# A change to a kernel

A Trainium2 kernel in Tile for eight cores. Each change is traced through the code before it is run; then its result is given, and at the end why.

## The inputs

From the reference program:

~~~python
kernel_name = 'mk_seq_preln_d1_jaxref_r8_66da82'
_drawn_inputs = setup_float32
def setup_float32(seed: int=0):
    np.random.seed(seed)
    _w = jnp.asarray
    def _L0_attn_setup():
        import jax, jax.numpy as jnp
        import numpy as np
        key = jax.random.key(0)
        ks = jax.random.split(key, 6)
        Bsz, S, H, N = (4, 512, 128, 32)
        return {'x': jax.random.normal(ks[0], (Bsz, S, H), jnp.float32), 'A': jax.random.normal(ks[1], (N, N), jnp.float32) * 0.01, 'Bm': jax.random.normal(ks[2], (N, N), jnp.float32) * 0.01, 'C': jax.random.normal(ks[3], (H, N), jnp.float32) * 0.01, 'D': jnp.full((H,), 0.01, jnp.float32), 'W_in': jax.random.normal(ks[4], (N, H), jnp.float32) / np.sqrt(H).astype(np.float32), 'b_in': jnp.zeros((N,), jnp.float32)}
    _L0_attn_in = _L0_attn_setup()
    def _L0_ffn_setup():
        import jax, jax.numpy as jnp
        import numpy as np
        D_MODEL = 128
        NUM_EXPERTS = 8
        HIDDEN = 512
        TOP_K = 2
        key = jax.random.key(0)
        ks = jax.random.split(key, 6)
        x = jax.random.normal(ks[0], (2, 128, D_MODEL), dtype=jnp.float32)
        gate_w = jax.random.normal(ks[1], (NUM_EXPERTS, D_MODEL), dtype=jnp.float32) * (1.0 / np.sqrt(D_MODEL))
        w1 = jax.random.normal(ks[2], (NUM_EXPERTS, HIDDEN, D_MODEL), dtype=jnp.float32) * (1.0 / np.sqrt(D_MODEL))
        b1 = jax.random.normal(ks[3], (NUM_EXPERTS, HIDDEN), dtype=jnp.float32) * 0.01
        w2 = jax.random.normal(ks[4], (NUM_EXPERTS, D_MODEL, HIDDEN), dtype=jnp.float32) * (1.0 / np.sqrt(HIDDEN))
        b2 = jax.random.normal(ks[5], (NUM_EXPERTS, D_MODEL), dtype=jnp.float32) * 0.01
        return {'x': x, 'gate_w': gate_w, 'w1': w1, 'b1': b1, 'w2': w2, 'b2': b2}
    _L0_ffn_in = _L0_ffn_setup()
    _d = {'L0_attn_x': _L0_attn_in['x'], 'L0_attn_A': _L0_attn_in['A'], 'L0_attn_Bm': _L0_attn_in['Bm'], 'L0_attn_C': _L0_attn_in['C'], 'L0_attn_D': _L0_attn_in['D'], 'L0_attn_W_in': _L0_attn_in['W_in'], 'L0_attn_b_in': _L0_attn_in['b_in'], 'L0_ffn_gate_w': _L0_ffn_in['gate_w'], 'L0_ffn_w1': _L0_ffn_in['w1'], 'L0_ffn_b1': _L0_ffn_in['b1'], 'L0_ffn_w2': _L0_ffn_in['w2'], 'L0_ffn_b2': _L0_ffn_in['b2']}
    _x0 = _d['L0_attn_x']
    _d['L0_attn_x'] = jax.random.normal(jax.random.fold_in(jax.random.key(0), 1), (16, 256, 128), dtype=_x0.dtype)
    del _x0
    return _d
def setup_float32(seed=0):
    import zlib
    import numpy as np
    out = dict(_drawn_inputs(seed))
    spreads = {'L0_attn_D': (0.009999999776482582, 0.6), 'L0_attn_b_in': (0.0, 0.8)}
    factors = {'L0_attn_A': 8.0,
     'L0_attn_Bm': 3.528,
     'L0_attn_C': 3.329,
     'L0_attn_W_in': 3.179,
     'L0_ffn_b1': 8.0,
     'L0_ffn_b2': 8.0}
    for name, (base, spread) in spreads.items():
        noise = np.random.default_rng([zlib.crc32(name.encode()), seed]).standard_normal(out[name].shape)
        drawn = base * np.exp(spread * noise) if base else spread * noise
        out[name] = jnp.asarray(drawn.astype(out[name].dtype))
    for name, factor in factors.items():
        out[name] = (out[name] * factor).astype(out[name].dtype)
    return out
def setup_inputs():
    return {k: jnp.asarray(v).astype(jnp.bfloat16) for k, v in setup_float32(0).items()}
~~~

## The kernel

This version passes the check below.

~~~python
import concourse.bass as bass
from concourse import mybir
from concourse.masks import make_identity
from concourse.libnrt import (
    PhysicalAddress,
    get_dma_mask_from_physical,
    logical_to_physical_core_id,
)
CORES = ("core_a", "core_b", "hbm")
BF = mybir.dt.bfloat16
F32 = mybir.dt.float32
ACTF = mybir.ActivationFunctionType
ALU = mybir.AluOpType
POOL = mybir.EngineType.Pool
ORDERED = {mybir.EngineType.PE, mybir.EngineType.Activation, mybir.EngineType.DVE, mybir.EngineType.Pool}
EPS = 1e-5
def input_shard_spec():
    return {"L0_attn_x": (CORES, None, None)}
def kernel(tc, ins, outs):
    nc = tc.nc
    V, S, T, G = nc.vector, nc.scalar, nc.tensor, nc.gpsimd
    x_in = ins["L0_attn_x"]
    out = outs[0]
    x_view = x_in.rearrange("s (c j) d -> (s c) j d", j=4)
    out_view = out.rearrange("(r s) (c j) d -> (s c) r j d", s=2, j=4)
    groups = [list(range(8))]
    with (
        tc.tile_pool(name="const", bufs=1) as cp,
        tc.tile_pool(name="work", bufs=1) as wp,
        tc.tile_pool(name="hs", bufs=3) as hp,
        tc.tile_pool(name="ps", bufs=1, space=bass.MemoryType.PSUM) as pp,
    ):
        x = cp.tile([128, 4, 128], BF, name="x")
        XR = cp.tile([128, 512], BF, name="XR")
        W1T = cp.tile([128, 8, 512], BF, name="W1T")
        W2T = cp.tile([128, 4, 8, 128], BF, name="W2T")
        PA = wp.tile([32, 2, 32], BF, name="PA")
        wi = cp.tile([32, 128], BF, name="wi")
        bm = cp.tile([32, 32], BF, name="bm")
        bi = cp.tile([32, 1], BF, name="bi")
        cn = cp.tile([128, 32], BF, name="cn")
        gn = cp.tile([8, 128], BF, name="gn")
        b1n = cp.tile([32, 128], BF, name="b1n")
        b2n = cp.tile([8, 128], BF, name="b2n")
        dcol = cp.tile([128, 1], BF, name="dcol")
        nc.sync.dma_start(out=PA[:, 0, :], in_=ins["L0_attn_A"][:, :])
        nc.scalar.dma_start(out=x[:], in_=x_view)
        nc.sync.dma_start(out=wi[:], in_=ins["L0_attn_W_in"][:, :])
        nc.sync.dma_start_transpose(out=XR[:], in_=x_in.rearrange("s t d -> (s t) d"))
        w1v = ins["L0_ffn_w1"].rearrange("e h d -> (e h) d")
        w2v = ins["L0_ffn_w2"].rearrange("e d h -> (e d) h")
        for a, b in ((0, 2), (2, 5), (5, 8)):
            nc.sync.dma_start_transpose(
                out=W1T[:, a:b, :].rearrange("d e h -> d (e h)"), in_=w1v[512 * a : 512 * b, :]
            )
            nc.sync.dma_start_transpose(
                out=W2T[:, :, a:b, :].rearrange("p c e d -> p c (e d)"), in_=w2v[128 * a : 128 * b, :]
            )
        def ps_s(shape, dt=F32, name="s"):
            return pp.tile(shape, dt, name=name, tag="s", bufs=2)
        def ps_h(shape, dt=F32, name="hh"):
            return pp.tile(shape, dt, name=name, tag="h", bufs=6)
        warm = cp.tile([128, 1], F32, name="warm")
        epst = cp.tile([128, 1], F32, name="epst")
        TW = cp.tile([32, 8, 32], BF, name="TW")
        PW = cp.tile([32, 15, 32], BF, name="PW")
        T8 = cp.tile([32, 5, 32], BF, name="T8")
        ones = cp.tile([128, 128], BF, name="ones")
        nones = cp.tile([128, 128], BF, name="nones")
        ST = cp.tile([32, 2, 64], BF, name="ST")
        ident = cp.tile([128, 128], BF, name="ident")
        recv = cp.tile([128, 7, 4, 128], BF, name="recv")
        bmT = cp.tile([32, 32], BF, name="bmT")
        bmT4 = cp.tile([32, 4, 32], BF, name="bmT4")
        gT = cp.tile([128, 8], BF, name="gT")
        Dm = cp.tile([128, 136], BF, name="Dm")
        CT = cp.tile([32, 136], BF, name="CT")
        CR = cp.tile([32, 4, 136], BF, name="CR")
        BD = cp.tile([128, 4, 136], BF, name="BD")
        ngs = cp.tile([128, 8], F32, name="ngs")
        b1T = cp.tile([128, 8, 4], F32, name="b1T")
        bB = cp.tile([128, 1], F32, name="bB")
        U = cp.tile([128, 4, 32], BF, name="U")
        UT = cp.tile([128, 2, 64], BF, name="UT")
        QP = cp.tile([128, 8, 32], BF, name="QP")
        XRv = XR[:].rearrange("d (sc j) -> d j sc", j=4)
        P1, P2 = PA[:, 0, :], PA[:, 1, :]
        order = tc.manual_schedule(engines=ORDERED)
        order.__enter__()
        G.dma_start(out=bm[:], in_=ins["L0_attn_Bm"][:, :])
        G.dma_start(out=cn[:], in_=ins["L0_attn_C"][:, :])
        G.dma_start(out=gn[:], in_=ins["L0_ffn_gate_w"][:, :])
        make_identity(nc, ident[:])
        G.tensor_copy(out=TW[:, 4, :], in_=ident[0:32, 0:32])
        G.tensor_copy(out=PW[:, 0, :], in_=ident[0:32, 0:32])
        G.dma_start(out=bi[:], in_=ins["L0_attn_b_in"][:].unsqueeze(1))
        G.dma_start(out=dcol[:], in_=ins["L0_attn_D"][:].unsqueeze(1))
        G.dma_start(out=b1n[:], in_=ins["L0_ffn_b1"].rearrange("e (hc p) -> (e hc) p", p=128))
        G.dma_start(out=b2n[:], in_=ins["L0_ffn_b2"][:, :])
        V.memset(warm[:], 1.0)
        V.memset(epst[:], EPS)
        V.memset(TW[:, 5:8, :], 0.0)
        V.memset(ones[:], 1.0)
        V.memset(nones[:], -1.0)
        V.memset(ST[:, :, 0:1], 0.0)
        S.activation(out=warm[:], in_=warm[:], func=ACTF.Sqrt)
        def step(parts):
            ps = []
            for dst, lhsT, rhs, n, eng in parts:
                p = ps_h([32, n, 32], name="pw")
                T.matmul(p[:], lhsT, rhs, start=True, stop=True)
                ps.append(p)
            def evict(i):
                dst, _, _, _, eng = parts[i]
                if eng is S:
                    S.copy(out=dst, in_=ps[i][:])
                else:
                    V.tensor_copy(out=dst, in_=ps[i][:])
            return evict
        st1 = wp.tile([128, 4, 6], F32, name="st1")
        mv1 = wp.tile([128, 4, 2], F32, name="mv1")
        rs1 = wp.tile([128, 4], F32, name="rs1")
        wjunk = wp.tile([32, 128], F32, name="wjunk")
        rmean = wp.tile([32, 1], F32, name="rmean")
        wic = wp.tile([32, 128], BF, name="wic")
        Vp = wp.tile([128, 32], BF, name="Vp")
        V.transpose(out=TW[:, 3, :], in_=P1)
        ev = step([(PA[:, 1:2], TW[:, 3, :], PA[:, 0:1], 1, S), (TW[:, 2:3], P1, TW[:, 3:4], 1, V)])
        V.bn_stats(out=st1[:, 0, :], in_=x[:, 0, :])
        ev(0)
        ev(1)
        ev = step([(PW[:, 1:2], TW[:, 2, :], PA[:, 1:2], 1, S), (TW[:, 0:2], P2, TW[:, 2:4], 2, V)])
        V.bn_stats(out=st1[:, 1, :], in_=x[:, 1, :])
        S.activation(out=wjunk[:], in_=wi[:], func=ACTF.Copy, scale=-1.0 / 128.0, accum_out=rmean[:])
        ev(0)
        ev(1)
        V.transpose(out=bmT[:], in_=bm[:])
        G.tensor_copy(out=bmT4[:], in_=bmT[:].unsqueeze(1).to_broadcast([32, 4, 32]))
        ev = step([(PW[:, 2:3], TW[:, 0, :], PW[:, 1:2], 1, S), (T8[:, 0:1], PW[:, 1, :], TW[:, 0:1], 1, V)])
        S.activation(out=wic[:], in_=wi[:], func=ACTF.Identity, bias=rmean[:])
        V.bn_stats(out=st1[:, 2, :], in_=x[:, 2, :])
        ev(0)
        ev(1)
        ev = step([(PW[:, 3:5], T8[:, 0, :], PW[:, 1:3], 2, S), (T8[:, 1:2], PW[:, 2, :], T8[:, 0:1], 1, V)])
        vps = ps_s([128, 32])
        T.matmul(vps[:], wic[:], bmT[:], start=True, stop=True)
        V.bn_stats(out=st1[:, 3, :], in_=x[:, 3, :])
        ev(0)
        ev(1)
        V.tensor_copy(out=Vp[:], in_=vps[:])
        ev = step([(PW[:, 5:9], T8[:, 1, :], PW[:, 1:5], 4, S), (T8[:, 2:3], PW[:, 4, :], T8[:, 1:2], 1, V)])
        wps = ps_s([128, 4, 32])
        for j in range(4):
            T.matmul(wps[:, j, :], XRv[:, j, :], Vp[:], start=True, stop=True)
        for j in range(4):
            V.bn_aggr(out=mv1[:, j, :], in_=st1[:, j, :])
        ev(0)
        S.activation(out=rs1[:], in_=mv1[:, :, 1], func=ACTF.Sqrt, bias=epst[:], scale=1.0)
        qps = ps_h([128, 8, 32])
        T.matmul(qps[:], TW[:, 1:5, :].rearrange("m j n -> m (j n)"), PW[:, 0:8, :], start=True, stop=True)
        V.reciprocal(out=rs1[:], in_=rs1[:])
        V.tensor_tensor(out=U[:], in0=wps[:], in1=rs1[:].unsqueeze(2).to_broadcast([128, 4, 32]), op=ALU.mult)
        ev(1)
        S.copy(out=QP[:], in_=qps[:])
        tps = ps_s([128, 128], BF)
        T.transpose(out=tps[:], in_=U[:].rearrange("p j n -> p (j n)"), identity=ident[:])
        bbp = ps_h([128, 1])
        T.matmul(bbp[:], bmT4[:].rearrange("p j n -> p (j n)"), bi[:], start=True, stop=True)
        S.copy(out=bB[:], in_=bbp[:])
        ev = step([(PW[:, 9:10], T8[:, 2, :], PW[:, 8:9], 1, S), (T8[:, 3:4], PW[:, 8, :], T8[:, 2:3], 1, V)])
        gps = ps_h([128, 8], BF)
        T.transpose(out=gps[:], in_=gn[:], identity=ident[:8, :8])
        cps = ps_h([32, 128], BF)
        T.transpose(out=cps[:], in_=cn[:], identity=ident[:])
        V.tensor_scalar(
            out=UT[:].rearrange("k s c -> k (s c)"), in0=tps[:], scalar1=bB[:], scalar2=None, op0=ALU.add
        )
        ev(0)
        ev(1)
        S.copy(out=gT[:], in_=gps[:])
        S.copy(out=CT[:, 0:128], in_=cps[:])
        sp1 = ps_s([32, 2, 64])
        for k in range(8):
            T.matmul(sp1[:, :, k:64], QP[:, k, :], UT[:, :, 0 : 64 - k], start=k == 0, stop=k == 7)
            if k == 3:
                ev = step([(PW[:, 10:12], T8[:, 3, :], PW[:, 8:10], 2, S), (T8[:, 4:5], PW[:, 9, :], T8[:, 3:4], 1, V)])
                ev(0)
                ev(1)
                cgp = ps_h([32, 8])
                T.matmul(cgp[:], cn[:], gT[:], start=True, stop=True)
                S.copy(out=CT[:, 128:136], in_=cgp[:])
        e2 = wp.tile([32, 2, 64], BF, name="e2")
        V.tensor_copy(out=e2[:], in_=sp1[:])
        ev = step([(PW[:, 12:15], T8[:, 4, :], PW[:, 8:11], 3, S)])
        ev(0)
        G.tensor_scalar(out=Dm[:, 0:128], in0=ident[:], scalar1=dcol[:], scalar2=None, op0=ALU.mult)
        G.tensor_scalar(out=Dm[:, 128:136], in0=gT[:], scalar1=dcol[:], scalar2=None, op0=ALU.mult)
        G.memset(recv[:], 0.0)
        rps = []
        for q in range(2):
            rp = ps_h([32, 2, 136])
            for jj in range(2):
                T.matmul(rp[:, jj, :], TW[:, 3 - 2 * q - jj, :], CT[:], start=True, stop=True)
            rps.append(rp)
            S.copy(out=CR[:, 2 * q : 2 * q + 2, :], in_=rp[:])
        sp2 = ps_s([32, 2, 64])
        for k in range(8):
            lhs = PW[:, 0 if k == 0 else 7 + k, :]
            T.matmul(sp2[:, :, 8 * k : 64], lhs, e2[:, :, 0 : 64 - 8 * k], start=k == 0, stop=k == 7)
        for q in range(2):
            gp = ps_h([128, 2, 136])
            for jj in range(2):
                j = 2 * q + jj
                T.matmul(
                    gp[:, jj, :], TW[:, 4 - j : 8 - j, :].rearrange("m j n -> m (j n)"), CT[:],
                    start=True, stop=True,
                )
            if q == 0:
                V.tensor_copy(out=BD[:, 0:2, :], in_=gp[:])
                V.tensor_copy(out=ST[:, :, 1:64], in_=sp2[:, :, 0:63])
            else:
                S.copy(out=BD[:, 2:4, :], in_=gp[:])
        gsp = ps_h([128, 8])
        T.matmul(gsp[:], nones[:], gT[:], start=True, stop=True)
        S.copy(out=ngs[:], in_=gsp[:])
        b1p = ps_h([128, 32], BF)
        T.transpose(out=b1p[:], in_=b1n[:], identity=ident[0:32, 0:32])
        S.copy(out=b1T[:].rearrange("p e c -> p (e c)"), in_=b1p[:])
        yl = [ps_h([128, 2, 136], name="yl") for _ in range(2)]
        for h in range(2):
            T.matmul(yl[h][:], ones[:], Dm[:].unsqueeze(1).to_broadcast([128, 2, 136]), start=True, stop=False)
            T.matmul(yl[h][:, :, 0:128], ident[:], x[:, 2 * h : 2 * h + 2, :], start=False, stop=False)
            for jj in range(2):
                T.matmul(yl[h][:, jj, 128:136], XRv[:, 2 * h + jj, :], gT[:], start=False, stop=False)
        for h in range(2):
            T.matmul(
                yl[h][:], UT[:].rearrange("k s c -> k (s c)"), BD[:, 2 * h : 2 * h + 2, :],
                start=False, stop=False,
            )
            T.matmul(
                yl[h][:], ST[:].rearrange("n s c -> n (s c)"), CR[:, 2 * h : 2 * h + 2, :],
                start=False, stop=True,
            )
        st2 = wp.tile([128, 4, 6], F32, name="st2")
        mv2 = wp.tile([128, 4, 2], F32, name="mv2")
        rs2 = wp.tile([128, 4], F32, name="rs2")
        nb2 = wp.tile([128, 1], F32, name="nb2")
        xn = wp.tile([128, 4, 128], BF, name="xn")
        XN = wp.tile([128, 4, 128], BF, name="XN")
        ex0 = wp.tile([128, 1], F32, name="ex0")
        def stats(h):
            for jj in range(2):
                V.bn_stats(out=st2[:, 2 * h + jj, :], in_=yl[h][:, jj, 0:128])
            for jj in range(2):
                V.bn_aggr(out=mv2[:, 2 * h + jj, :], in_=st2[:, 2 * h + jj, :])
            hs_ = slice(2 * h, 2 * h + 2)
            S.activation(out=rs2[:, hs_], in_=mv2[:, hs_, 1], func=ACTF.Sqrt, bias=epst[:], scale=1.0)
        def recip(h):
            hs_ = slice(2 * h, 2 * h + 2)
            V.reciprocal(out=rs2[:, hs_], in_=rs2[:, hs_])
        def norm(j):
            V.tensor_scalar(
                out=xn[:, j, :], in0=yl[j // 2][:, j % 2, 0:128], scalar1=mv2[:, j, 0:1],
                scalar2=rs2[:, j : j + 1], op0=ALU.subtract, op1=ALU.mult,
            )
        tp2s = []
        def turn(h):
            tp2 = ps_s([128, 2, 128], BF)
            for jj in range(2):
                T.transpose(out=tp2[:, jj, :], in_=xn[:, 2 * h + jj, :], identity=ident[:])
            V.tensor_copy(out=XN[:, 2 * h : 2 * h + 2, :], in_=tp2[:])
        stats(0)
        V.bn_stats(out=st2[:, 2, :], in_=yl[1][:, 0, 0:128])
        recip(0)
        V.scalar_tensor_tensor(
            out=nb2[:], in0=mv2[:, 1, 0:1], scalar=-1.0, in1=rs2[:, 1:2], op0=ALU.mult, op1=ALU.mult,
        )
        S.activation(out=xn[:, 1, :], in_=yl[0][:, 1, 0:128], func=ACTF.Identity, bias=nb2[:], scale=rs2[:, 1:2])
        norm(0)
        V.bn_stats(out=st2[:, 3, :], in_=yl[1][:, 1, 0:128])
        for j in (2, 3):
            V.bn_aggr(out=mv2[:, j, :], in_=st2[:, j, :])
        S.activation(out=rs2[:, 2:4], in_=mv2[:, 2:4, 1], func=ACTF.Sqrt, bias=epst[:], scale=1.0)
        S.activation(out=ex0[:], in_=rs2[:, 2:3], func=ACTF.Exp, scale=0.0)
        turn(0)
        recip(1)
        norm(2)
        norm(3)
        turn(1)
        lg = wp.tile([128, 4, 8], F32, name="lg")
        m8 = wp.tile([128, 4, 8], F32, name="m8")
        msk = wp.tile([128, 4, 8], F32, name="msk")
        dl = wp.tile([128, 4, 8], F32, name="dl")
        ex = wp.tile([128, 4, 8], F32, name="ex")
        den = wp.tile([128, 4], F32, name="den")
        cw = wp.tile([128, 4, 8], F32, name="cw")
        cwb = wp.tile([128, 4, 8], BF, name="cwb")
        acc = wp.tile([128, 4, 128], F32, name="acc")
        def gate_a():
            for j in range(4):
                V.scalar_tensor_tensor(
                    out=lg[:, j, :], in0=ngs[:], scalar=mv2[:, j, 0:1], in1=yl[j // 2][:, j % 2, 128:136],
                    op0=ALU.mult, op1=ALU.add,
                )
            for j in range(4):
                V.max(out=m8[:, j, :], in_=lg[:, j, :])
            V.tensor_tensor(out=dl[:], in0=lg[:], in1=m8[:, :, 0:1].to_broadcast([128, 4, 8]), op=ALU.subtract)
            V.tensor_tensor(out=msk[:], in0=lg[:], in1=m8[:, :, 1:2].to_broadcast([128, 4, 8]), op=ALU.is_ge)
            V.tensor_tensor(out=dl[:], in0=dl[:], in1=rs2[:].unsqueeze(2).to_broadcast([128, 4, 8]), op=ALU.mult)
        def gate_b():
            S.activation(out=ex[:], in_=dl[:], func=ACTF.Exp)
        def gate_c():
            V.tensor_tensor(out=ex[:], in0=ex[:], in1=msk[:], op=ALU.mult)
            V.reduce_sum(out=den[:], in_=ex[:], axis=mybir.AxisListType.X)
            V.reciprocal(out=den[:], in_=den[:])
            V.tensor_tensor(out=cw[:], in0=ex[:], in1=den[:].unsqueeze(2).to_broadcast([128, 4, 8]), op=ALU.mult)
            G.tensor_copy(out=cwb[:], in_=cw[:])
        def b2_a():
            ctp = ps_s([8, 4, 128], BF)
            for j in range(4):
                T.transpose(out=ctp[:, j, :], in_=cwb[:, j, :], identity=ident[:])
            cT = wp.tile([8, 4, 128], BF, name="cT")
            V.tensor_copy(out=cT[:], in_=ctp[:])
            return cT
        def b2_b(cT):
            b2p = ps_s([128, 4, 128])
            for j in range(4):
                T.matmul(b2p[:, j, :], cT[:, j, :], b2n[:], start=True, stop=True)
            V.tensor_tensor(out=acc[:], in0=b2p[:], in1=acc[:], op=ALU.add)
        ob = cp.tile([128, 4, 128], BF, name="ob")
        def up_mm(e, js):
            n = len(js)
            hs = hp.tile([128, 4, 128 * n], BF, name="hs", tag="hs%d" % n)
            h = []
            for hc in range(4):
                h.append(ps_h([128, 128 * n], name="h"))
                T.matmul(
                    h[hc][:], W1T[:, e, 128 * hc : 128 * hc + 128], XN[:, js[0] : js[-1] + 1, :], start=True, stop=True,
                )
            return hs, h
        def up_ev(e, hs, h, hc, eng):
            bias = b1T[:, e, hc : hc + 1]
            if eng is S:
                S.activation(out=hs[:, hc, :], in_=h[hc][:], func=ACTF.Relu, bias=bias)
            else:
                V.tensor_scalar(out=hs[:, hc, :], in0=h[hc][:], scalar1=bias, scalar2=0.0, op0=ALU.add, op1=ALU.max)
        def up(e, js, dve=3):
            hs, h = up_mm(e, js)
            for hc in range(4):
                up_ev(e, hs, h, hc, V if hc == dve else S)
            return hs
        def down(e, js, hs):
            last = e == 7
            o = ps_s([128, len(js), 128], name="o")
            for jj, j in enumerate(js):
                for hc in range(4):
                    T.matmul(
                        o[:, jj, :], hs[:, hc, 128 * jj : 128 * jj + 128], W2T[:, hc, e, :],
                        start=hc == 0, stop=hc == 3,
                    )
            for jj, j in enumerate(js):
                V.scalar_tensor_tensor(
                    out=(ob if last else acc)[:, j, :], in0=o[:, jj, :], scalar=cw[:, j, e : e + 1],
                    in1=acc[:, j, :], op0=ALU.mult, op1=ALU.add,
                )
        lo, hi, al = [0, 1], [2, 3], [0, 1, 2, 3]
        pid = nc.sync.partition_id()
        with tc.collective(replica_groups=groups, shared_outs=[recv[:]], sems=2) as cc:
            def send(hf):
                js = slice(2 * hf, 2 * hf + 2)
                for arm in tc.SwitchCoreId([POOL]):
                    rank = arm.logical % 8
                    base = arm.logical - rank
                    phys = [
                        logical_to_physical_core_id(base + r, arm.node_id_4, trn_type="TRN2")
                        for r in range(8)
                    ]
                    if rank == 0:
                        cc.wait_entry_barrier(synchronizes=[recv[:]])
                        inc = sum(
                            get_dma_mask_from_physical(phys[r], phys[0]).bit_count() for r in range(1, 8)
                        )
                        cc.wait_inc(cc.sems[hf], inc, acquire=[recv[:]])
                    else:
                        pa = PhysicalAddress.from_phys(phys[0], node_id=arm.node_id_4)
                        cc.remote_dma(
                            recv[:, rank - 1, js, :], ob[:, js, :], remote_sem=cc.sems[hf],
                            pid=pa.pnc, routing_id=pa.rid,
                            dma_engine_mask=get_dma_mask_from_physical(phys[rank], phys[0]),
                        )
                with tc.If(pid == 0):
                    nc.sync.dma_start(out=out_view[:, 0, js, :], in_=ob[:, js, :])
                    nc.sync.dma_start(out=out_view[:, 1:8, js, :], in_=recv[:, :, js, :])
            gate_a()
            h0l = up(0, lo, None)
            gate_b()
            for h in range(2):
                S.copy(out=acc[:, 2 * h : 2 * h + 2, :], in_=yl[h][:, :, 0:128])
            h0h = up(0, hi, 3)
            gate_c()
            h1 = up(1, al)
            down(0, lo, h0l)
            down(0, hi, h0h)
            cT = b2_a()
            h2 = up(2, al)
            down(1, al, h1)
            b2_b(cT)
            prev = (2, al, h2)
            for e, js in [(e, al) for e in range(3, 6)] + [(6, lo), (7, lo), (6, hi), (7, hi)]:
                hs = up(e, js)
                down(*prev)
                if prev[0] == 7:
                    order.__exit__(None, None, None)
                    send(0)
                    order = tc.manual_schedule(engines=ORDERED)
                    order.__enter__()
                prev = (e, js, hs)
            down(*prev)
            order.__exit__(None, None, None)
            send(1)
~~~

## The check

Each version is built for the chip and then run in the instruction-level simulator with its race detector on. The run must end, and the outputs must be finite and agree with the reference within bounds. A version can fail by a data race, a semaphore race, a deadlock, NaN or inf, wrong values, a read of memory that it has not written, or a refusal by the build. The simulator fills memory that was never written with NaN and refuses most reads of bytes that still belong to an earlier tile. Tile gives a tile its slot at its first write; tiles of one tag take their slots in the order in which the code first writes them, while other ready work may be reordered; a deadlock over slots is found when the kernel is built.

## Change 1, to the kernel above

~~~diff
--- before.py
+++ after.py
@@ -59,7 +59,7 @@
         def ps_s(shape, dt=F32, name="s"):
             return pp.tile(shape, dt, name=name, tag="s", bufs=2)
         def ps_h(shape, dt=F32, name="hh"):
-            return pp.tile(shape, dt, name=name, tag="h", bufs=6)
+            return pp.tile(shape, dt, name=name, tag="h", bufs=4)
         warm = cp.tile([128, 1], F32, name="warm")
         epst = cp.tile([128, 1], F32, name="epst")
         TW = cp.tile([32, 8, 32], BF, name="TW")
@@ -69,7 +69,8 @@
         nones = cp.tile([128, 128], BF, name="nones")
         ST = cp.tile([32, 2, 64], BF, name="ST")
         ident = cp.tile([128, 128], BF, name="ident")
-        recv = cp.tile([128, 7, 4, 128], BF, name="recv")
+        pieces = (slice(0, 2), slice(2, 3), slice(3, 4))
+        recv = [cp.tile([128, 7, p.stop - p.start, 128], BF, name="recv%d" % i) for i, p in enumerate(pieces)]
         bmT = cp.tile([32, 32], BF, name="bmT")
         bmT4 = cp.tile([32, 4, 32], BF, name="bmT4")
         gT = cp.tile([128, 8], BF, name="gT")
@@ -91,19 +92,26 @@
         G.dma_start(out=cn[:], in_=ins["L0_attn_C"][:, :])
         G.dma_start(out=gn[:], in_=ins["L0_ffn_gate_w"][:, :])
         make_identity(nc, ident[:])
+        G.dma_start(out=bi[:], in_=ins["L0_attn_b_in"][:].unsqueeze(1))
+        G.dma_start(out=dcol[:], in_=ins["L0_attn_D"][:].unsqueeze(1))
         G.tensor_copy(out=TW[:, 4, :], in_=ident[0:32, 0:32])
         G.tensor_copy(out=PW[:, 0, :], in_=ident[0:32, 0:32])
-        G.dma_start(out=bi[:], in_=ins["L0_attn_b_in"][:].unsqueeze(1))
-        G.dma_start(out=dcol[:], in_=ins["L0_attn_D"][:].unsqueeze(1))
         G.dma_start(out=b1n[:], in_=ins["L0_ffn_b1"].rearrange("e (hc p) -> (e hc) p", p=128))
         G.dma_start(out=b2n[:], in_=ins["L0_ffn_b2"][:, :])
         V.memset(warm[:], 1.0)
+        V.memset(ones[:], 1.0)
         V.memset(epst[:], EPS)
         V.memset(TW[:, 5:8, :], 0.0)
-        V.memset(ones[:], 1.0)
         V.memset(nones[:], -1.0)
         V.memset(ST[:, :, 0:1], 0.0)
         S.activation(out=warm[:], in_=warm[:], func=ACTF.Sqrt)
+        def fill(n, w=4):
+            p = ps_h([128, 128 * w], name="fill")
+            for _ in range(n):
+                T.matmul(
+                    p[:].rearrange("a (w b) -> a w b", w=w), ones[:],
+                    ones[:].unsqueeze(1).to_broadcast([128, w, 128]), start=True, stop=True,
+                )
         def step(parts):
             ps = []
             for dst, lhsT, rhs, n, eng in parts:
@@ -124,30 +132,41 @@
         rmean = wp.tile([32, 1], F32, name="rmean")
         wic = wp.tile([32, 128], BF, name="wic")
         Vp = wp.tile([128, 32], BF, name="Vp")
+        yl = [pp.tile([128, 2, 136], F32, name="yl", tag="y", bufs=2) for _ in range(2)]
+        fill(4)
         V.transpose(out=TW[:, 3, :], in_=P1)
         ev = step([(PA[:, 1:2], TW[:, 3, :], PA[:, 0:1], 1, S), (TW[:, 2:3], P1, TW[:, 3:4], 1, V)])
+        fill(1, 2)
+        ev(0)
+        ev(1)
+        ev = step([(PW[:, 1:2], TW[:, 2, :], PA[:, 1:2], 1, S), (TW[:, 0:2], P2, TW[:, 2:4], 2, V)])
+        fill(1, 2)
         V.bn_stats(out=st1[:, 0, :], in_=x[:, 0, :])
         ev(0)
-        ev(1)
-        ev = step([(PW[:, 1:2], TW[:, 2, :], PA[:, 1:2], 1, S), (TW[:, 0:2], P2, TW[:, 2:4], 2, V)])
+        S.activation(out=wjunk[:], in_=wi[:], func=ACTF.Copy, scale=-1.0 / 128.0, accum_out=rmean[:])
+        ev(1)
+        ev = step([(PW[:, 2:3], TW[:, 0, :], PW[:, 1:2], 1, S), (T8[:, 0:1], PW[:, 1, :], TW[:, 0:1], 1, V)])
+        cps = ps_h([32, 128], BF)
+        T.transpose(out=cps[:], in_=cn[:], identity=ident[:])
         V.bn_stats(out=st1[:, 1, :], in_=x[:, 1, :])
-        S.activation(out=wjunk[:], in_=wi[:], func=ACTF.Copy, scale=-1.0 / 128.0, accum_out=rmean[:])
-        ev(0)
-        ev(1)
+        ev(0)
+        ev(1)
+        S.activation(out=wic[:], in_=wi[:], func=ACTF.Identity, bias=rmean[:])
         V.transpose(out=bmT[:], in_=bm[:])
         G.tensor_copy(out=bmT4[:], in_=bmT[:].unsqueeze(1).to_broadcast([32, 4, 32]))
-        ev = step([(PW[:, 2:3], TW[:, 0, :], PW[:, 1:2], 1, S), (T8[:, 0:1], PW[:, 1, :], TW[:, 0:1], 1, V)])
-        S.activation(out=wic[:], in_=wi[:], func=ACTF.Identity, bias=rmean[:])
-        V.bn_stats(out=st1[:, 2, :], in_=x[:, 2, :])
-        ev(0)
-        ev(1)
         ev = step([(PW[:, 3:5], T8[:, 0, :], PW[:, 1:3], 2, S), (T8[:, 1:2], PW[:, 2, :], T8[:, 0:1], 1, V)])
+        gps = ps_h([128, 8], BF)
+        T.transpose(out=gps[:], in_=gn[:], identity=ident[:8, :8])
         vps = ps_s([128, 32])
         T.matmul(vps[:], wic[:], bmT[:], start=True, stop=True)
+        V.bn_stats(out=st1[:, 2, :], in_=x[:, 2, :])
+        ev(0)
+        ev(1)
+        S.copy(out=CT[:, 0:128], in_=cps[:])
         V.bn_stats(out=st1[:, 3, :], in_=x[:, 3, :])
-        ev(0)
-        ev(1)
         V.tensor_copy(out=Vp[:], in_=vps[:])
+        for h in range(2):
+            T.matmul(yl[h][:, :, 0:128], ident[:], x[:, 2 * h : 2 * h + 2, :], start=True, stop=False)
         ev = step([(PW[:, 5:9], T8[:, 1, :], PW[:, 1:5], 4, S), (T8[:, 2:3], PW[:, 4, :], T8[:, 1:2], 1, V)])
         wps = ps_s([128, 4, 32])
         for j in range(4):
@@ -156,29 +175,32 @@
             V.bn_aggr(out=mv1[:, j, :], in_=st1[:, j, :])
         ev(0)
         S.activation(out=rs1[:], in_=mv1[:, :, 1], func=ACTF.Sqrt, bias=epst[:], scale=1.0)
+        S.copy(out=gT[:], in_=gps[:])
+        G.tensor_scalar(out=Dm[:, 0:128], in0=ident[:], scalar1=dcol[:], scalar2=None, op0=ALU.mult)
+        G.tensor_scalar(out=Dm[:, 128:136], in0=gT[:], scalar1=dcol[:], scalar2=None, op0=ALU.mult)
+        bbp = ps_h([128, 1])
+        T.matmul(bbp[:], bmT4[:].rearrange("p j n -> p (j n)"), bi[:], start=True, stop=True)
         qps = ps_h([128, 8, 32])
         T.matmul(qps[:], TW[:, 1:5, :].rearrange("m j n -> m (j n)"), PW[:, 0:8, :], start=True, stop=True)
         V.reciprocal(out=rs1[:], in_=rs1[:])
         V.tensor_tensor(out=U[:], in0=wps[:], in1=rs1[:].unsqueeze(2).to_broadcast([128, 4, 32]), op=ALU.mult)
         ev(1)
+        S.copy(out=bB[:], in_=bbp[:])
         S.copy(out=QP[:], in_=qps[:])
+        cgp = ps_h([32, 8])
+        T.matmul(cgp[:], cn[:], gT[:], start=True, stop=True)
+        S.copy(out=CT[:, 128:136], in_=cgp[:])
         tps = ps_s([128, 128], BF)
         T.transpose(out=tps[:], in_=U[:].rearrange("p j n -> p (j n)"), identity=ident[:])
-        bbp = ps_h([128, 1])
-        T.matmul(bbp[:], bmT4[:].rearrange("p j n -> p (j n)"), bi[:], start=True, stop=True)
-        S.copy(out=bB[:], in_=bbp[:])
+        for h in range(2):
+            for jj in range(2):
+                T.matmul(yl[h][:, jj, 128:136], XRv[:, 2 * h + jj, :], gT[:], start=False, stop=False)
         ev = step([(PW[:, 9:10], T8[:, 2, :], PW[:, 8:9], 1, S), (T8[:, 3:4], PW[:, 8, :], T8[:, 2:3], 1, V)])
-        gps = ps_h([128, 8], BF)
-        T.transpose(out=gps[:], in_=gn[:], identity=ident[:8, :8])
-        cps = ps_h([32, 128], BF)
-        T.transpose(out=cps[:], in_=cn[:], identity=ident[:])
         V.tensor_scalar(
             out=UT[:].rearrange("k s c -> k (s c)"), in0=tps[:], scalar1=bB[:], scalar2=None, op0=ALU.add
         )
         ev(0)
         ev(1)
-        S.copy(out=gT[:], in_=gps[:])
-        S.copy(out=CT[:, 0:128], in_=cps[:])
         sp1 = ps_s([32, 2, 64])
         for k in range(8):
             T.matmul(sp1[:, :, k:64], QP[:, k, :], UT[:, :, 0 : 64 - k], start=k == 0, stop=k == 7)
@@ -186,27 +208,10 @@
                 ev = step([(PW[:, 10:12], T8[:, 3, :], PW[:, 8:10], 2, S), (T8[:, 4:5], PW[:, 9, :], T8[:, 3:4], 1, V)])
                 ev(0)
                 ev(1)
-                cgp = ps_h([32, 8])
-                T.matmul(cgp[:], cn[:], gT[:], start=True, stop=True)
-                S.copy(out=CT[:, 128:136], in_=cgp[:])
         e2 = wp.tile([32, 2, 64], BF, name="e2")
         V.tensor_copy(out=e2[:], in_=sp1[:])
         ev = step([(PW[:, 12:15], T8[:, 4, :], PW[:, 8:11], 3, S)])
         ev(0)
-        G.tensor_scalar(out=Dm[:, 0:128], in0=ident[:], scalar1=dcol[:], scalar2=None, op0=ALU.mult)
-        G.tensor_scalar(out=Dm[:, 128:136], in0=gT[:], scalar1=dcol[:], scalar2=None, op0=ALU.mult)
-        G.memset(recv[:], 0.0)
-        rps = []
-        for q in range(2):
-            rp = ps_h([32, 2, 136])
-            for jj in range(2):
-                T.matmul(rp[:, jj, :], TW[:, 3 - 2 * q - jj, :], CT[:], start=True, stop=True)
-            rps.append(rp)
-            S.copy(out=CR[:, 2 * q : 2 * q + 2, :], in_=rp[:])
-        sp2 = ps_s([32, 2, 64])
-        for k in range(8):
-            lhs = PW[:, 0 if k == 0 else 7 + k, :]
-            T.matmul(sp2[:, :, 8 * k : 64], lhs, e2[:, :, 0 : 64 - 8 * k], start=k == 0, stop=k == 7)
         for q in range(2):
             gp = ps_h([128, 2, 136])
             for jj in range(2):
@@ -217,35 +222,42 @@
                 )
             if q == 0:
                 V.tensor_copy(out=BD[:, 0:2, :], in_=gp[:])
-                V.tensor_copy(out=ST[:, :, 1:64], in_=sp2[:, :, 0:63])
             else:
                 S.copy(out=BD[:, 2:4, :], in_=gp[:])
+        sp2 = ps_s([32, 2, 64])
+        for k in range(8):
+            lhs = PW[:, 0 if k == 0 else 7 + k, :]
+            T.matmul(sp2[:, :, 8 * k : 64], lhs, e2[:, :, 0 : 64 - 8 * k], start=k == 0, stop=k == 7)
+        for q in range(2):
+            rp = ps_h([32, 2, 136])
+            for jj in range(2):
+                T.matmul(rp[:, jj, :], TW[:, 3 - 2 * q - jj, :], CT[:], start=True, stop=True)
+            S.copy(out=CR[:, 2 * q : 2 * q + 2, :], in_=rp[:])
+        V.tensor_copy(out=ST[:, :, 1:64], in_=sp2[:, :, 0:63])
+        for h in range(2):
+            T.matmul(yl[h][:], ones[:], Dm[:].unsqueeze(1).to_broadcast([128, 2, 136]), start=False, stop=False)
+        for h in range(2):
+            T.matmul(
+                yl[h][:], UT[:].rearrange("k s c -> k (s c)"), BD[:, 2 * h : 2 * h + 2, :],
+                start=False, stop=False,
+            )
+        for h in range(2):
+            T.matmul(
+                yl[h][:], ST[:].rearrange("n s c -> n (s c)"), CR[:, 2 * h : 2 * h + 2, :],
+                start=False, stop=True,
+            )
         gsp = ps_h([128, 8])
         T.matmul(gsp[:], nones[:], gT[:], start=True, stop=True)
         S.copy(out=ngs[:], in_=gsp[:])
         b1p = ps_h([128, 32], BF)
         T.transpose(out=b1p[:], in_=b1n[:], identity=ident[0:32, 0:32])
         S.copy(out=b1T[:].rearrange("p e c -> p (e c)"), in_=b1p[:])
-        yl = [ps_h([128, 2, 136], name="yl") for _ in range(2)]
-        for h in range(2):
-            T.matmul(yl[h][:], ones[:], Dm[:].unsqueeze(1).to_broadcast([128, 2, 136]), start=True, stop=False)
-            T.matmul(yl[h][:, :, 0:128], ident[:], x[:, 2 * h : 2 * h + 2, :], start=False, stop=False)
-            for jj in range(2):
-                T.matmul(yl[h][:, jj, 128:136], XRv[:, 2 * h + jj, :], gT[:], start=False, stop=False)
-        for h in range(2):
-            T.matmul(
-                yl[h][:], UT[:].rearrange("k s c -> k (s c)"), BD[:, 2 * h : 2 * h + 2, :],
-                start=False, stop=False,
-            )
-            T.matmul(
-                yl[h][:], ST[:].rearrange("n s c -> n (s c)"), CR[:, 2 * h : 2 * h + 2, :],
-                start=False, stop=True,
-            )
+        fill(10, 1)
         st2 = wp.tile([128, 4, 6], F32, name="st2")
         mv2 = wp.tile([128, 4, 2], F32, name="mv2")
         rs2 = wp.tile([128, 4], F32, name="rs2")
         nb2 = wp.tile([128, 1], F32, name="nb2")
-        xn = wp.tile([128, 4, 128], BF, name="xn")
+        xn = [wp.tile([128, 128], BF, name="xn%d" % j) for j in range(4)]
         XN = wp.tile([128, 4, 128], BF, name="XN")
         ex0 = wp.tile([128, 1], F32, name="ex0")
         def stats(h):
@@ -260,14 +272,14 @@
             V.reciprocal(out=rs2[:, hs_], in_=rs2[:, hs_])
         def norm(j):
             V.tensor_scalar(
-                out=xn[:, j, :], in0=yl[j // 2][:, j % 2, 0:128], scalar1=mv2[:, j, 0:1],
+                out=xn[j][:], in0=yl[j // 2][:, j % 2, 0:128], scalar1=mv2[:, j, 0:1],
                 scalar2=rs2[:, j : j + 1], op0=ALU.subtract, op1=ALU.mult,
             )
         tp2s = []
         def turn(h):
             tp2 = ps_s([128, 2, 128], BF)
             for jj in range(2):
-                T.transpose(out=tp2[:, jj, :], in_=xn[:, 2 * h + jj, :], identity=ident[:])
+                T.transpose(out=tp2[:, jj, :], in_=xn[2 * h + jj][:], identity=ident[:])
             V.tensor_copy(out=XN[:, 2 * h : 2 * h + 2, :], in_=tp2[:])
         stats(0)
         V.bn_stats(out=st2[:, 2, :], in_=yl[1][:, 0, 0:128])
@@ -275,13 +287,13 @@
         V.scalar_tensor_tensor(
             out=nb2[:], in0=mv2[:, 1, 0:1], scalar=-1.0, in1=rs2[:, 1:2], op0=ALU.mult, op1=ALU.mult,
         )
-        S.activation(out=xn[:, 1, :], in_=yl[0][:, 1, 0:128], func=ACTF.Identity, bias=nb2[:], scale=rs2[:, 1:2])
+        S.activation(out=xn[1][:], in_=yl[0][:, 1, 0:128], func=ACTF.Identity, bias=nb2[:], scale=rs2[:, 1:2])
         norm(0)
         V.bn_stats(out=st2[:, 3, :], in_=yl[1][:, 1, 0:128])
         for j in (2, 3):
             V.bn_aggr(out=mv2[:, j, :], in_=st2[:, j, :])
         S.activation(out=rs2[:, 2:4], in_=mv2[:, 2:4, 1], func=ACTF.Sqrt, bias=epst[:], scale=1.0)
-        S.activation(out=ex0[:], in_=rs2[:, 2:3], func=ACTF.Exp, scale=0.0)
+        S.activation(out=ex0[:], in_=warm[:], func=ACTF.Exp, scale=0.0)
         turn(0)
         recip(1)
         norm(2)
@@ -327,13 +339,17 @@
             for j in range(4):
                 T.matmul(b2p[:, j, :], cT[:, j, :], b2n[:], start=True, stop=True)
             V.tensor_tensor(out=acc[:], in0=b2p[:], in1=acc[:], op=ALU.add)
-        ob = cp.tile([128, 4, 128], BF, name="ob")
+        ob = [cp.tile([128, p.stop - p.start, 128], BF, name="ob%d" % i) for i, p in enumerate(pieces)]
+        place = {j: (i, j - p.start) for i, p in enumerate(pieces) for j in range(p.start, p.stop)}
         def up_mm(e, js):
             n = len(js)
             hs = hp.tile([128, 4, 128 * n], BF, name="hs", tag="hs%d" % n)
             h = []
             for hc in range(4):
-                h.append(ps_h([128, 128 * n], name="h"))
+                if hc == 3 and e > 0:
+                    h.append(pp.tile([128, 128 * n], F32, name="h", tag="y", bufs=2))
+                else:
+                    h.append(ps_h([128, 128 * n], name="h"))
                 T.matmul(
                     h[hc][:], W1T[:, e, 128 * hc : 128 * hc + 128], XN[:, js[0] : js[-1] + 1, :], start=True, stop=True,
                 )
@@ -349,25 +365,25 @@
             for hc in range(4):
                 up_ev(e, hs, h, hc, V if hc == dve else S)
             return hs
-        def down(e, js, hs):
-            last = e == 7
+        def down(e, js, hs, base=0):
             o = ps_s([128, len(js), 128], name="o")
             for jj, j in enumerate(js):
                 for hc in range(4):
                     T.matmul(
-                        o[:, jj, :], hs[:, hc, 128 * jj : 128 * jj + 128], W2T[:, hc, e, :],
+                        o[:, jj, :], hs[:, hc, 128 * (j - base) : 128 * (j - base) + 128], W2T[:, hc, e, :],
                         start=hc == 0, stop=hc == 3,
                     )
             for jj, j in enumerate(js):
+                i, k = place[j]
                 V.scalar_tensor_tensor(
-                    out=(ob if last else acc)[:, j, :], in0=o[:, jj, :], scalar=cw[:, j, e : e + 1],
-                    in1=acc[:, j, :], op0=ALU.mult, op1=ALU.add,
+                    out=ob[i][:, k, :] if e == 7 else acc[:, j, :], in0=o[:, jj, :],
+                    scalar=cw[:, j, e : e + 1], in1=acc[:, j, :], op0=ALU.mult, op1=ALU.add,
                 )
         lo, hi, al = [0, 1], [2, 3], [0, 1, 2, 3]
         pid = nc.sync.partition_id()
-        with tc.collective(replica_groups=groups, shared_outs=[recv[:]], sems=2) as cc:
+        with tc.collective(replica_groups=groups, shared_outs=[r[:] for r in recv], sems=3) as cc:
             def send(hf):
-                js = slice(2 * hf, 2 * hf + 2)
+                js = pieces[hf]
                 for arm in tc.SwitchCoreId([POOL]):
                     rank = arm.logical % 8
                     base = arm.logical - rank
@@ -376,21 +392,21 @@
                         for r in range(8)
                     ]
                     if rank == 0:
-                        cc.wait_entry_barrier(synchronizes=[recv[:]])
+                        cc.wait_entry_barrier(synchronizes=[recv[hf][:]])
                         inc = sum(
                             get_dma_mask_from_physical(phys[r], phys[0]).bit_count() for r in range(1, 8)
                         )
-                        cc.wait_inc(cc.sems[hf], inc, acquire=[recv[:]])
+                        cc.wait_inc(cc.sems[hf], inc, acquire=[recv[hf][:]])
                     else:
                         pa = PhysicalAddress.from_phys(phys[0], node_id=arm.node_id_4)
                         cc.remote_dma(
-                            recv[:, rank - 1, js, :], ob[:, js, :], remote_sem=cc.sems[hf],
+                            recv[hf][:, rank - 1], ob[hf][:], remote_sem=cc.sems[hf],
                             pid=pa.pnc, routing_id=pa.rid,
                             dma_engine_mask=get_dma_mask_from_physical(phys[rank], phys[0]),
                         )
                 with tc.If(pid == 0):
-                    nc.sync.dma_start(out=out_view[:, 0, js, :], in_=ob[:, js, :])
-                    nc.sync.dma_start(out=out_view[:, 1:8, js, :], in_=recv[:, :, js, :])
+                    nc.sync.dma_start(out=out_view[:, 0, js, :], in_=ob[hf][:])
+                    nc.sync.dma_start(out=out_view[:, 1:8, js, :], in_=recv[hf][:])
             gate_a()
             h0l = up(0, lo, None)
             gate_b()
@@ -400,21 +416,36 @@
             gate_c()
             h1 = up(1, al)
             down(0, lo, h0l)
-            down(0, hi, h0h)
+            down(0, hi, h0h, 2)
+            h2 = up(2, al)
             cT = b2_a()
-            h2 = up(2, al)
             down(1, al, h1)
+            h3 = up(3, al)
             b2_b(cT)
-            prev = (2, al, h2)
-            for e, js in [(e, al) for e in range(3, 6)] + [(6, lo), (7, lo), (6, hi), (7, hi)]:
-                hs = up(e, js)
+            down(2, al, h2)
+            prev = (3, al, h3)
+            for e in (4, 5):
+                hs = up(e, al)
                 down(*prev)
-                if prev[0] == 7:
-                    order.__exit__(None, None, None)
-                    send(0)
-                    order = tc.manual_schedule(engines=ORDERED)
-                    order.__enter__()
-                prev = (e, js, hs)
+                prev = (e, al, hs)
+            h6l = up(6, lo)
             down(*prev)
+            h7l = up(7, lo)
+            down(6, lo, h6l)
+            h6h = up(6, hi)
+            down(7, lo, h7l)
+            order.__exit__(None, None, None)
+            send(0)
+            order = tc.manual_schedule(engines=ORDERED)
+            order.__enter__()
+            h7h = up(7, hi)
+            down(6, [2], h6h, 2)
+            down(6, [3], h6h, 2)
+            down(7, [2], h7h, 2)
             order.__exit__(None, None, None)
             send(1)
+            order = tc.manual_schedule(engines=ORDERED)
+            order.__enter__()
+            down(7, [3], h7h, 2)
+            order.__exit__(None, None, None)
+            send(2)
~~~

### Trace

1. Hunks in order.
 - Tag "h" goes from 6 to 4 slots.
 - `recv` becomes three tiles, [128,7,2,128], [128,7,1,128] and [128,7,1,128].
 - DMAs and memsets are reordered, and `fill` is added.
 - `yl` moves to a new tag "y" with 2 slots.
 - `cps`, `gps`, `bbp`, `cgp`, the `Dm` work and the first `yl` matmuls move earlier.
 - `G.memset(recv[:], 0.0)` is removed.
 - The `gp`, `sp2` and `rp` blocks are permuted.
 - `xn` becomes four tiles, and `ex0` reads `warm`.
 - `ob` is split by `pieces`, and `up_mm` puts hc 3 of e > 0 into tag "y".
 - `down` gains `base`.
 - Three semaphores and three sends replace two, and the expert tail is rewritten.

2. PSUM space. Before: s 2 + h 6 = 8 banks. After: s 2 + h 4 + y 2 = 8 banks. The largest "y" tile is [128,512] fp32, 2048 bytes, which is one bank. `yl` needs 2·136·4 = 1088 bytes. It fits exactly.

3. Fill. `V.memset(ones[:], 1.0)` precedes `fill(4)`, so each operand is written. Output widths are 512, 256 and 128 columns, within one bank. These tiles are never read, so their slots go free after the matmuls.

4. Can four "h" slots lock the early part? Numbering first writes in PE order:
 - 1 fill, 2–3 step one, 4 fill, 5–6 step two, 7 fill, 8–9 step three, 10 `cps`, 11–12 step four, 13 `gps`, 14–15 step five, 16 `bbp`, 17 `qps`, 18 `cgp`.
 - Tile 6 waits at most for 2, released by step one's `ev(0)`, coded earlier.
 - At 13 the live tiles are 10, 11, 12 and 13, exactly four; 9 was evicted by step three's `ev(1)`.
 - Tile 14 waits at most for 10, released by `S.copy(out=CT[:, 0:128], in_=cps[:])`, coded before step five.
 - Tile 17 waits at most for 13, released by `S.copy(out=gT[:], in_=gps[:])`. On ScalarE that sits behind the `rs1` Sqrt, which needs only `bn_aggr`, and VectorE reaches that before any need for `qps`. No cycle.

5. The later "h" tiles: 19–20 step six take 15 and 16, released by `ev(1)` and the `bB` copy. Tiles 21–22 take 17 and 18. Then 23 step eight, 24–25 `gp`, 26–27 `rp`, 28 `gsp`, 29 `b1p` and 30 fill each wait at most for the tiles up to four before, whose evictions are coded earlier on ScalarE or VectorE. The middle trip, tile 26, waits at most for step seven's evictions, the V `ev(1)` among them, which precedes `e2`. The ring closes.

6. The moved reads. `gT` is written before `cgp`, `Dm[:, 128:136]` and the `yl` logit matmuls. `bmT` is transposed before `vps`. `CT` is complete before the first `gp`. `PW[:, 12:15]` is evicted before `sp2`. `ST[:, :, 1:64]` is copied before the last `yl` matmuls. `bi` and `dcol` load earlier than before. All four `bn_stats` on `x` come before `bn_aggr`.

7. The `yl` accumulation is no longer opened over all 136 columns: `T.matmul(yl[h][:, :, 0:128], ident[:], ..., start=True, stop=False)`. Do columns 128:136 add onto stale data? The Trainium skill's PSUM page says that a `first_mm` clears the bits of the whole 2 KiB bank over the written quadrants. The output has 128 partitions, so all four quadrants are cleared. The start=False write to `yl[h][:, jj, 128:136]` therefore finds clear bits and overwrites. The `ones`/`Dm`, `BD` and `CR` products then add. Nothing else opens a group in those banks meanwhile, so the sum is the same set of terms.

8. Tag "y" reuse. The first h tile there is e = 1, hc 3, taking `yl[0]`'s slot. Its readers are the norms, `gate_a` and the `S.copy` into `acc`, all coded before `h1 = up(1, al)`. Expert 2 takes `yl[1]`, and expert 3 takes expert 1's tile, evicted by V inside `up(1)`. For e = 0 all four tiles use "h": `up(0, hi)` waits for the evictions of `up(0, lo)`, ahead of it on ScalarE; `gate_b` between them needs only `gate_a`. No cycle.

9. Tag "s". Order: vps, wps, tps, sp1, sp2, two tp2, o(0,lo), o(0,hi), ctp, o(1), b2p, o(2) and so on. ctp takes o(0,lo)'s slot, released by accumulations ahead on VectorE; b2p takes ctp's, released by the `cT` copy before `down(1)`. The tail of single-column o tiles follows the same pattern.

10. `hs` with 3 buffers. hs4: h1, h2, h3 fill it; expert 4 needs h1, consumed by `down(1, al, h1)`; expert 5 needs h2, consumed by `down(2, al, h2)`. hs2: h0l, h0h, h6l; h7l takes h0l, h6h takes h0h, h7h takes h6l after `down(6, lo, h6l)`. All are coded in time.

11. Values in the tail. Loop trips: up 4, down 3; up 5, down 4; then `down(*prev)` is expert 5. Columns 0–1 get 6 then 7; columns 2 and 3 each get 6 then 7. With base 2, j = 2 reads 0:128 and j = 3 reads 128:256 of `hs`, correct. `place` gives 0→(0,0), 1→(0,1), 2→(1,0), 3→(2,0). b2 is added after expert 1, and the sum is unaffected. Each `ob` element is written before its send.

12. Send shapes. `recv[1][:, rank - 1]` is [128,1,128], as is `ob[1]`; `out_view[:, 1:8, 2:3, :]` is [128,7,1,128], as is `recv[1]`. Semaphore hf = 0, 1, 2 matches `sems=3`, one wait per semaphore with the mask count summed over seven peers. No increments mix.

13. The removed memset was `recv`'s only local write. Does core 0 read unwritten bytes? Ranks 1 to 7 write slices 0 to 6 of each piece, whole. `cc.wait_inc(..., acquire=[recv[hf][:]])` precedes the read, and only core 0 reads under `tc.If(pid == 0)`. Whether `shared_outs` or `remote_dma` gives the tile its slot as a write is builder code not printed; `recv` is named as the remote destination there, which is a write in the code. Separate tiles also let each barrier name only its own piece.

14. `xn` is now four tiles; every `xn[j]` is written before its transpose. `ex0` reads `warm`, initialised and finite.

15. No fault follows from the printed lines. The riskiest new access is core 0's read of `recv[hf]` without a prior local write, closed by `wait_inc` with its acquire and by full coverage from seven peers; next is the partial `yl` start, closed by the bank-wide clearing. A pass is expected, with the unseen collective handling as the remaining doubt.

Verdict before the run: it passes the check (chance of passing: 77 in 100).

### Result

The version passed the check.

## Why change 1 passed

A near version deadlocked:

~~~text
concourse.bass_interp.DeadlockException: Deadlock detected!
Tile h_426 (needed by I-427, InstMatmult from kernel.py::362) is waiting for a slot of tag 'y' of pool 'ps' (bufs=2); all of that tag's slots are held by yl_183, yl_184.
If the tiles on a line above must be live at the same time, raise bufs= for their tag or give some of them another tag.
Core 0, ins I-431, InstActivation from kernel.py::369 deadlocked waiting for instruction I-427, InstMatmult from kernel.py::362 to complete in instruction I-431
Core 0, ins I-432, InstActivation from kernel.py::332 deadlocked waiting for instruction I-431, InstActivation from kernel.py::369 to start in instruction I-432
[cut]
~~~

From that version to this one (the hunks that bear on the fault; 2 others are left out):

~~~diff
--- before.py
+++ after.py
@@ -356,5 +347,5 @@
             h = []
             for hc in range(4):
-                if hc == 3:
+                if hc == 3 and e > 0:
                     h.append(pp.tile([128, 128 * n], F32, name="h", tag="y", bufs=2))
                 else:
~~~

The likeliest break was the new two-slot tag "y", which both `yl` tiles fill until their last readers finish. One of those readers is ScalarE's copy of `yl[h][:, :, 0:128]` into `acc`, coded after `up(0, lo, None)` and `gate_b()`.

In the near version the test was `if hc == 3:`, so expert 0's fourth tile also asked for tag "y". The message says `h_426` waits for a slot held by `yl_183, yl_184`. Matmul I-427 needs that slot. Activation I-431, likely that tile's Relu since `up(0, lo, None)` evicts everything on ScalarE, waits for I-427, and I-432, likely `gate_b`'s Exp, waits behind I-431. The copies that would free `yl` come after both, so the cycle closes.

`if hc == 3 and e > 0:` gives expert 0 four "h" tiles. Tag "y" is first reused by expert 1, whose `up(1, al)` is coded after `gate_a` and those copies. The rule comes from the message and the stated slot rule: a tile waits until an earlier tile of its tag is released, and ordered engines cannot skip ahead.

Such a deadlock, found while building, gives no program, so nothing reaches a chip.

The trace in hindsight. Step 8 decided it: "For e = 0 all four tiles use "h"", together with the readers of `yl` coded before `h1 = up(1, al)`. It did not spell out that the `acc` copies sit on ScalarE behind the evictions of `up(0, lo, None)`, which is why that call must stay off tag "y". Step 15 ranked `recv` and the partial `yl` start as riskiest and left tag "y" out.

Step 8's list of the readers of `yl` leaves out the `bn_stats` calls, which are coded before `gate_a` and change nothing.

The pass settles, for the simulator, the doubt of step 13 about `recv` without a local memset, which rested on collective code not printed, and the accumulation argument of step 7.

To carry over. When later tiles take over the PSUM tag of long-lived tiles, check on each ordered engine that the last reader of the old tile is coded before any instruction that waits for the new one.
